# A change to a kernel

A Trainium2 kernel in raw Bass. Each change is traced through the code before it is run; then its result is given, and at the end why.

## The inputs

From the reference program:

~~~python
kernel_name = 'mk_conv_seq_d2_conv_nhwc512_r4_3c9ce2'
~~~

The reference program's inputs, by name, type and shape:

~~~text
x: float32 [4, 32, 32, 128]
L0_conv_attn_mask: float32 [16, 64, 64]
L0_conv_norm1_g: float32 [128]
L0_conv_norm1_b: float32 [128]
L0_conv_qkv_w: float32 [384, 128]
L0_conv_qkv_b: float32 [384]
L0_conv_proj_w: float32 [128, 128]
L0_conv_proj_b: float32 [128]
L0_conv_norm2_g: float32 [128]
L0_conv_norm2_b: float32 [128]
L0_conv_fc1_w: float32 [1024, 128]
L0_conv_fc1_b: float32 [1024]
L0_conv_fc2_w: float32 [128, 512]
L0_conv_fc2_b: float32 [128]
L1_conv_Wq: float32 [128, 16]
L1_conv_bq: float32 [16]
L1_conv_Wk: float32 [128, 16]
L1_conv_bk: float32 [16]
L1_conv_Wv: float32 [128, 128]
L1_conv_bv: float32 [128]
L1_conv_gamma: float32 [1]
~~~

## The kernel

This version passes the check below. Parts that the changes do not touch are left out, as marked.

~~~python
from contextlib import ExitStack
import concourse.bass as bass
import numpy as np
from concourse import mybir
F32 = mybir.dt.float32
F16 = mybir.dt.float16
BF16 = mybir.dt.bfloat16
ALU = mybir.AluOpType
ACT = mybir.ActivationFunctionType
AX = mybir.AxisListType
B, H, W, DIM = 4, 32, 32, 128
WIN, SHIFT = 8, 4
# ... lines 13 to 16 left out
PAIRS = WPAIRS * B
TOK = B * H * W
# ... lines 19 to 25 left out
NB = H * W
BT = NB // 128
# ... lines 28 to 37 left out
def build(nc, t):
    ctx = ExitStack()
    with ctx:
        def sb(name, shape, dt=F32):
            return ctx.enter_context(nc.sbuf_tensor(name, shape, dt))
        def sem(name):
            return ctx.enter_context(nc.semaphore(name))
# ... lines 45 to 102 left out
        ps = ctx.enter_context(nc.psum_tensor("ps", [128, 8, 512], F32))
# ... lines 104 to 213 left out
        def mlp_pool(pool):
# ... lines 215 to 223 left out
            def low_of_a(c, u):
                pool.wait_ge(a_hi, c + 1)
                wait(pool, a_turned, c - 1)
                pool.tensor_tensor(al[:, u].rearrange("p t d -> p (t d)"),
                                   a_all[:, at(c * TPC, TPC)].rearrange("p t e h d -> p (t e h d)"),
                                   ah[:, u].rearrange("p t d -> p (t d)"), ALU.subtract).then_inc(a_lo, 1)
# ... lines 230 to 234 left out
            def low_of_h(b, k):
                pool.wait_ge(hh_done, b * SPLIT + k + 1)
                wait(pool, h_used, b * HBLK)
                pool.tensor_tensor(hl[:, k, :], hid[:, k, :], hh[:, k, :], ALU.subtract).then_inc(hl_done, 1)
# ... lines 239 to 266 left out
            def early(left):
# ... lines 268 to 271 left out
                if left == 4:
                    pool.wait_ge(fc1_w_hi, 1)
                    pool.tensor_tensor(fc1_w16[:, 1, :], w_scaled[:], fc1_w16[:, 0, :], ALU.subtract).then_inc(fc1_w_lo, 1)
# ... lines 275 to 278 left out
                if left == 0:
                    pool.wait_ge(fc2_w_hi, 1)
                    pool.tensor_tensor(fc2_w16[:, 1], fc2_ws[:, 0:SPLIT], fc2_w16[:, 0], ALU.subtract).then_inc(fc2_w_lo, 1)
# ... lines 282 to 290 left out
        def mlp_pe(pe):
# ... lines 292 to 301 left out
            def fc2(b, k):
# ... lines 303 to 310 left out
                for tile in range(TPC):
                    rows = slice(128 * tile, 128 * tile + 128)
# ... lines 313 to 335 left out
            def turn_a(c, u):
                out = ps[:, at_bank(c), :].bitcast(F16).rearrange("p (t s q) -> p t s q", t=TPC, s=2)
                for s, src in enumerate((ah, al)):
                    for k in range(TPC):
                        for e in range(2):
                            for r in range(2):
                                rows = slice(64 * r, 64 * r + 64)
# ... lines 343 to 356 left out
            def first_batch(c, slot):
# ... lines 358 to 363 left out
                if tile is not None:
# ... lines 365 to 368 left out
                    cols = slice(128 * n, 128 * n + 128)
# ... lines 370 to 441 left out
        def mlp_dve(dve):
# ... lines 443 to 485 left out
            def turned_y(c, u):
                dve.wait_ge(l2_turned, c + 1)
                dve.wait_ge(l2_hi, c + 1)
                dve.tensor_tensor(y_t[:, u, 1, :], ps[:, YT_BANK, :], y_t[:, u, 0, :], ALU.subtract)\
# ... lines 490 to 571 left out
        def mlp_act(act):
# ... lines 573 to 577 left out
            def high_of_h(b, k):
                act.wait_ge(h_done, b * HBLK + k + 1)
                wait(act, h_used, b * HBLK)
                act.activation(hh[:, k, :], hid[:, k, :], ACT.Copy).then_inc(hh_done, 1)
            def high_of_a(c, u):
# ... lines 583 to 585 left out
                act.activation(ah[:, u].rearrange("p t d -> p (t d)"),
                               a_all[:, at(c * TPC, TPC)].rearrange("p t e h d -> p (t e h d)"), ACT.Copy)\
                    .then_inc(a_hi, 1)
            def high_of_y(c, u):
                act.wait_ge(l2_turned, c + 1)
                act.activation(y_t[:, u, 0, :], ps[:, YT_BANK, :], ACT.Copy).then_inc(l2_hi, 1)
# ... lines 592 to 595 left out
            def first_batch(c, slot):
# ... lines 597 to 600 left out
                if c == CHUNKS:
                    if slot < 2:
                        high_rows(act, 1, slot)
                    if slot == 3:
                        act.activation(warm4[:], gbv[:, 0:1], ACT.Exp)
# ... lines 606 to 630 left out
            def early(left):
                if left == 5:
                    act.wait_ge(fc1_w_scaled, 1)
                    act.activation(fc1_w16[:, 0, :], w_scaled[:], ACT.Copy).then_inc(fc1_w_hi, 1)
                if left == 2:
                    high_of_y(0, 0)
                if left == 1:
                    act.wait_ge(fc1_b_ready, 2)
                    act.activation(warm2[:], fc1_bias[:, 0:1], ACT.Silu)
                    act.activation(fc2_ws[:].rearrange("p k d -> p (k d)"), fc2_w[:].rearrange("p k d -> p (k d)"),
                                   ACT.Copy, scale=WSCALE).then_inc(fc2_w_scaled, 1)
                    act.wait_ge(fc2_w_scaled, 1)
                    act.activation(fc2_w16[:, 0].rearrange("p k d -> p (k d)"),
                                   fc2_ws[:, 0:SPLIT].rearrange("p k d -> p (k d)"), ACT.Copy).then_inc(fc2_w_hi, 1)
# ... lines 645 to 655 left out
        with ExitStack() as st:
# ... lines 657 to 683 left out
            FIRST, LAST = -2, PAIRS + 2
# ... lines 685 to 694 left out
            def other_steps(eng, body, mlp_early):
# ... lines 696 to 700 left out
                for n in range(LOOP_TO, LAST + 1):
                    body(n, n // 2, n % WPAIRS)
                    mlp_early(LAST - n)
# ... lines 704 to 712 left out
            def _(sp):
# ... lines 714 to 723 left out
                def body(n, it, w):
                    r = w % BUFS
                    if valid(n, -1):
# ... lines 727 to 729 left out
                        for j in range(2 if at_step(n, -1) else 4):
                            rows = slice(ROWS * j, ROWS * j + ROWS)
                            sp.dma_start(k_t[rows, (r + 1) % BUFS, j], qk_t[rows, (r + 1) % 2, 1]).then_inc(kz_ready[(r + 1) % 2], 16)
                steps(sp, body, nothing)
            def pe_pairs(pe):
# ... lines 735 to 758 left out
                def masked(bank, w, side, parts):
                    for part in range(parts):
                        for b in range(2):
                            mm = mask16[:, part, side, w:w + 1, :].broadcast_to([128, 8, WTOK])
                            pe.matmul(ps[:, bank + b, :].rearrange("p (h k) -> p h k", h=8), identb[:], mm,
                                      start=(part == 0), stop=False, skip_group_check=True)
                def scores(queries, keys, w, parts):
                    masked(S_BANK, w, 0, parts)
                    for c in range(4):
                        for e in range(2):
                            rows = slice(64 * e, 64 * e + 64)
# ... lines 770 to 774 left out
                def scores_turned(keys, queries, w, parts):
                    masked(ST_BANK, w, 1, parts)
                    for h in range(HEADS):
                        for e in range(2):
                            rows = slice(64 * e, 64 * e + 64)
# ... lines 780 to 788 left out
                def body(n, it, w, parts):
# ... lines 790 to 792 left out
                    if valid(n, -2):
                        wait(pe, rope_done, n + 2)
                        pe.wait_ge(ln_ready, (n + 2) // TPC + 1 if isinstance(n, int) and n < LOOP_FROM else CHUNKS)
                        project(qkv_ps[:, 0:2 * DIM], n + 2, slice(0, 2 * DIM)).then_inc(qk_done, 1)
# ... lines 797 to 835 left out
                    if valid(n, 1):
                        wait(pe, vlo_done, n - 1)
                        wait(pe, q2_ready, n)
                        project(v_ps, n - 1, slice(2 * DIM, 3 * DIM)).then_inc(v_done, 1)
# ... lines 840 to 851 left out
            def _(dve):
# ... lines 853 to 872 left out
                def ln_lo_of(c):
                    dve.wait_ge(ln_hi, c + 1)
                    dve.tensor_tensor(xn_all[:, TPC * c:TPC * c + TPC, 1, :],
                                      ps[:, LN_BANK[c], :].rearrange("p (t q) -> p t q", t=TPC),
                                      xn_all[:, TPC * c:TPC * c + TPC, 0, :], ALU.subtract).then_inc(ln_ready, 1)
# ... lines 878 to 888 left out
                dve.scalar_tensor_tensor(out=qkv_b16[32:33, :], in0=b_sum[32:33, :], scalar=WSCALE,
                                         in1=qkv_b16[32:33, :], op0=ALU.mult, op1=ALU.subtract).then_inc(qkv_b_ready, 1)
# ... lines 891 to 893 left out
                dve.tensor_reduce(mask_max[:], halves.rearrange("p (m two) -> p m two", two=2)[:, :, 0], AX.X,
                                  ALU.max, negate=True).then_inc(mask_top, 1)
                dve.wait_ge(attn_loaded, 16 * len(ATTN))
                def body(n, it, w):
# ... lines 898 to 919 left out
                    if valid(n, 2):
                        dve.wait_ge(vhi_done, n - 1)
                        for e in range(2):
                            rows = slice(64 * e, 64 * e + 64)
                            last = dve.tensor_tensor(
                                v_lo[rows, u, :, e, :, 0:HD], v_ps[rows, :].rearrange("p (h r d) -> p h r d", r=2, d=HD),
                                v_hi[rows, u, :, e, :, 0:HD], ALU.subtract)
                        last.then_inc(vlo_done, 1)
                    if valid(n, 0):
# ... lines 929 to 936 left out
                        dve.scalar_tensor_tensor(out=lo, in0=mx_ps, scalar=-1.0 / MSCALE, in1=hi,
                                                 op0=ALU.mult, op1=ALU.subtract).then_inc(mlo_done, 1)
# ... lines 939 to 943 left out
                    if valid(n, 3):
# ... lines 945 to 948 left out
                        for r in range(2):
                            rows = slice(64 * r, 64 * r + 64)
# ... lines 951 to 957 left out
            def _(act):
# ... lines 959 to 966 left out
                def copy(out, in_):
                    return act.activation(out, in_, ACT.Copy)
# ... lines 969 to 982 left out
                act.activation(warm[:], v_hi[:, 0, 0, 0, 0, 0:1], ACT.Exp)
# ... lines 984 to 993 left out
                def body(n, it, w):
# ... lines 995 to 997 left out
                    if isinstance(n, int):
                        mlp_act(act)[2](LAST - n)
# ... lines 1000 to 1008 left out
                    if at_step(n, -1):
                        act.wait_ge(qt_ready, 1)
                        act.wait_ge(keys_set, 1)
                        for j in (2, 3):
                            rows = slice(ROWS * j, ROWS * j + ROWS)
                            act.dma_start(k_t[rows, 0, j], qk_t[rows, 0, 1]).then_inc(kz_ready[0], 16)
                        ln_norm_of(2)
                    if at_step(n, 0):
                        ln_norm_of(3)
                        act.wait_ge(attn_loaded, 16 * len(ATTN))
                        act.activation(proj_ws[:], proj_w[:], ACT.Copy, scale=WSCALE).then_inc(proj_w_scaled, 1)
# ... lines 1020 to 1023 left out
                    if valid(n, 1):
                        act.wait_ge(st_done, n)
                        wait(act, plo_done, n - 2)
                        act.activation(e_buf[:, v], ps[:, ST_BANK:ST_BANK + 2, :].rearrange("p b (h q) -> p (b h) q", h=8),
                                       ACT.Exp).then_inc(exp_done, 1)
# ... lines 1029 to 1031 left out
                    if valid(n, 1):
                        act.wait_ge(v_done, n)
                        wait(act, pv_done, n - 2)
                        for e in range(2):
                            rows = slice(64 * e, 64 * e + 64)
# ... lines 1037 to 1049 left out
            def _(pool):
                for k, (part, value) in enumerate(((v_hi[:], 0.0), (v_lo[:], 0.0),
# ... lines 1052 to 1055 left out
                    pool.memset(part, value).then_inc(v_set, 1)
# ... lines 1057 to 1064 left out
                    pool.tensor_tensor(rstd[:, c, :], veps[:, c, :], ln_const[:, 0, :], ALU.pow).then_inc(ln_pool, 1)
                    pool.wait_ge(ln_pool, 3 * c + 3)
                    pool.tensor_tensor(nmr[:, c, :], nmean[:, c, :], rstd[:, c, :], ALU.mult).then_inc(ln_rstd, 1)
                ln_rstd_of(0)
                ln_rstd_of(1)
                pool.wait_ge(qkv_w_hi, 1)
                pool.tensor_tensor(qkv_w16[:, 1, :], w_scaled[:, 0:3 * DIM], qkv_w16[:, 0, :], ALU.subtract)\
                    .then_inc(qkv_w_lo, 1)
                pool.wait_ge(rows_set, 3)
                def body(n, it, w):
                    r = w % BUFS
                    u = r % 2
                    k = (r + 2) % BUFS
                    if valid(n, -2):
                        pool.wait_ge(rope_done, n + 3)
                        wait(pool, lo_done, n + 2)
                        pool.tensor_tensor(
                            rot[:, u].rearrange("p a h (s d) -> p (a h) s d", s=2),
                            ta[:, u].rearrange("p a h (s d) -> p (a h) s d", s=2),
                            tb[:, u].rearrange("p a h (s d) -> p (a h) s d", s=2)[:, :, ::-1, :], ALU.add)\
                            .then_inc(r_done, 1)
                    if valid(n, 2):
                        pool.wait_ge(phi_done, n - 1)
                        pool.tensor_tensor(p_lo[:, u], e_buf[:, u], p_hi[:, u], ALU.subtract).then_inc(plo_done, 1)
                    if valid(n, -2):
                        pool.wait_ge(hi_done, n + 3)
                        pool.tensor_tensor(q_rows[:, k, :, 16:24], rot[:, u, 0], q_rows[:, k, :, 0:8], ALU.subtract)
                        pool.memset(q_rows[:, k, :, MAXROW:MAXROW + 2], 0.0)
                        pool.tensor_tensor(k_rows[:, u, :, 8:16], rot[:, u, 1], k_rows[:, u, :, 0:8], ALU.subtract)\
                            .then_inc(lo_done, 1)
                    if at_step(n, -1):
                        ln_rstd_of(2)
                        pool.memset(k_t[:, 2:BUFS].bitcast(F32), 0.0).then_inc(keys_set, 1)
                        ln_rstd_of(3)
                        pool.wait_ge(mask_known, 1)
                        with pool.If(pool.value_load(mask_any[0:1, 0:1].bitcast(mybir.dt.int32)) > 0):
                            pool.wait_ge(mask_hi, 1)
                            pool.tensor_tensor(mrest[:].rearrange("p s w k -> p (s w k)"),
                                               mask_f[:].rearrange("p s w k -> p (s w k)"),
                                               mask16[:, 0].rearrange("p s w k -> p (s w k)"), ALU.subtract)\
                                .then_inc(mask_mid, 1)
                            pool.wait_ge(mask_mid, 1)
                            pool.tensor_copy(mask16[:, 1].rearrange("p s w k -> p (s w k)"),
                                             mrest[:].rearrange("p s w k -> p (s w k)")).then_inc(mask_mid, 1)
                            pool.wait_ge(mask_mid, 2)
                            pool.tensor_tensor(mask16[:, 2].rearrange("p s w k -> p (s w k)"),
                                               mrest[:].rearrange("p s w k -> p (s w k)"),
                                               mask16[:, 1].rearrange("p s w k -> p (s w k)"), ALU.subtract)\
                                .then_inc(mask_lo, 1)
                    if isinstance(n, int) and 0 <= n < 4:
                        ln_rstd_of(4 + n)
                    if at_step(n, 1):
                        pool.wait_ge(proj_w_hi, 1)
                        pool.tensor_tensor(proj_w16[:, 1, :], proj_ws[:], proj_w16[:, 0, :], ALU.subtract)\
                            .then_inc(proj_w_lo, 1)
                steps(pool, body, mlp_pool(pool)[1])
        until_mlp.close()
        x2_all = sb("x2_all", [128, TOK])
        sg = sb("sg", [128, 2, CHUNK])
        hid = sb("hid", [128, HBLK, CHUNK])
        hh = sb("hh", [128, SPLIT, CHUNK], F16)
        hl = sb("hl", [128, SPLIT, CHUNK], F16)
        mh = sb("mh", [128, 2, BT, 128], F16)
        mconst = sb("mconst", [128, 128], F16)
        val = sb("val", [128, 2, 2, BT, DIM + 4], F16)
        fg_done = sem("fg_done")
        fg_hi = sem("fg_hi")
        fg_ready = sem("fg_ready")
        y_ready = [sem(f"y_ready{k}") for k in range(3)]
        v4_done = sem("v4_done")
        v4_hi = sem("v4_hi")
        v4_ready = sem("v4_ready")
        s4_done = sem("s4_done")
        max4_done = sem("max4_done")
        mh_hi = sem("mh_hi")
        mh_ready = sem("mh_ready")
        mt_done = sem("mt_done")
        mrow_ready = sem("mrow_ready")
        st4_done = sem("st4_done")
        exp4_done = sem("exp4_done")
# ... lines 1145 to 1150 stand in the diff
        rec4_done = sem("rec4_done")
        o_ready = sem("o_ready")
        fin_done = sem("fin_done")
        o_fin = sem("o_fin")
        stored = [sem(f"stored{u}") for u in range(2)]
        half_done = sem("half_done")
# ... lines 1157 to 1162 stand in the diff
        fg_bm = sb("fg_bm", [128, 1])
        fgh = sb("fgh", [128, 2, 512], F16)
        xr = sb("xr", [128, 3, NB], F16)
        yr = sb("yr", [128, 3, NB], F16)
        mrows = sb("mrows", [128, 2, NB], F16)
        mx = sb("mx4", [128, TILES])
        mxh = sb("mxh", [128, BT, 2])
        e4 = sb("e4", [128, E_BUFS, NB])
        eh = sb("eh", [128, H_BUFS, NB], F16)
        el = sb("el", [128, H_BUFS, NB], F16)
        rg = sb("rg", [128, BT])
        fin = sb("fin", [128, 3, DIM])
        ob = sb("ob", [128, 2, BT, DIM])
        S4, ST4, PV4, AUX = 0, 2, 4, 7
        pv4 = ps[:, PV4:PV4 + 3, 0:3 * (DIM + 4)].rearrange("p k (n d) -> p k n d", n=3)
        def two(bank):
            return ps[:, bank:bank + 2, :].rearrange("p a b -> p (a b)")
        def blocks(j):
            return range(3 * j, min(3 * j + 3, BT))
        def fg_count(b, h):
            return 2 * b + h + 1
        def fg_bank(b, h):
            return ((FIRST_BANK, FIRST_BANK), (PRJ_BANK, YT_BANK))[b][h] if b < 2 else AUX
        def v_bank(b, h):
            return (PRJ_BANK, YT_BANK)[h] if b == 0 else AUX
        def tokens(b, first, count):
            return x2_all[:, b * NB + first:b * NB + first + count]
        def project_fg(pe, b, h):
            pe.matmul(ps[:, fg_bank(b, h), :], fg_w[:], tokens(b, 512 * h, 512), start=True, stop=True)\
                .then_inc(fg_done, 1)
        def four_tiles(pe, b, h, bank, right):
            for k in range(4):
                last = pe.matmul(ps[:, bank, 128 * k:128 * k + 128], tokens(b, 512 * h + 128 * k, 128), right,
                                 start=(k == 0), stop=True, skip_group_check=True)
            return last
        def project_v(pe, b, h):
            four_tiles(pe, b, h, v_bank(b, h), wv[:]).then_inc(v4_done, 1)
        def turn_maxima(pe, b, bank):
            pe.wait_ge(mh_ready, b * BT + BT)
            out = ps[:, bank, :].bitcast(F16)
            for n in range(BT):
                last = pe.transpose(out[:, 128 * n:128 * n + 128], mh[:, b % 2, n, :], ident16[:])
            last.then_inc(mt_done, 1)
        def factors(dve):
            dve.wait_ge(pads_set, PADS)
            dve.scalar_tensor_tensor(out=gbv[:], in0=bv[:, 0], scalar=cols[:, 1:2], in1=bv[:, 1], op0=ALU.mult,
                                     op1=ALU.add).then_inc(pads_set, 1)
            dve.tensor_scalar(fg_bm[:], fg_b[:, 0:1], fg_b[:, 1:2], None, ALU.mult).then_inc(pads_set, 1)
        def rows_of(dve, b, h):
            count = fg_count(b, h)
            dve.wait_ge(fg_hi, count)
            if b == 3:
                dve.wait_ge(st4_done, BT)
            dve.scalar_tensor_tensor(out=xr[:, b % 3, 512 * h:512 * h + 512], in0=ps[:, fg_bank(b, h), :],
                                     scalar=fg_b[:, 0:1], in1=fgh[:, count % 2, :], op0=ALU.add,
                                     op1=ALU.subtract).then_inc(fg_ready, 1)
        def low_values(dve, b, h):
            dve.wait_ge(v4_hi, 2 * b + h + 1)
            dve.scalar_tensor_tensor(out=val[:, b % 2, 1, 4 * h:4 * h + 4, 0:DIM],
                                     in0=ps[:, v_bank(b, h), :].rearrange("p (n d) -> p n d", n=4),
                                     scalar=VSCALE, in1=val[:, b % 2, 0, 4 * h:4 * h + 4, 0:DIM],
                                     op0=ALU.mult, op1=ALU.subtract).then_inc(v4_ready, 1)
        def maxima_turned(dve, b, bank):
            dve.wait_ge(mt_done, b + 1)
            if b >= 2:
                dve.wait_ge(st4_done, (b - 1) * BT)
            dve.tensor_copy(mrows[:, b % 2, :], ps[:, bank, :].bitcast(F16)).then_inc(mrow_ready, 1)
        def high_rows(act, b, h):
            count = fg_count(b, h)
            act.wait_ge(fg_done, count)
            wait(act, fg_ready, count - 2)
            act.activation(fgh[:, count % 2, :], ps[:, fg_bank(b, h), :], ACT.Identity, bias=fg_bm[:],
                           scale=fg_b[:, 1:2]).then_inc(fg_hi, 1)
        def high_values(act, b, h):
            act.wait_ge(v4_done, 2 * b + h + 1)
            wait(act, pv4_done, (b - 1) * BT)
            act.activation(val[:, b % 2, 0, 4 * h:4 * h + 4, 0:DIM],
                           ps[:, v_bank(b, h), :].rearrange("p (n d) -> p n d", n=4), ACT.Copy,
                           scale=VSCALE).then_inc(v4_hi, 1)
        def mlp_steps(eng, body):
            for c in range(1, CHUNKS + 2):
                body(c, c % 2)
        @block.gpsimd
        def _(pool):
            body, early = mlp_pool(pool)
            mlp_steps(pool, body)
        def pe_mlp(pe):
            body, early, bias, turn_x2 = mlp_pe(pe)
            mlp_steps(pe, body)
        @block.vector
        def _(dve):
            body, early, bias = mlp_dve(dve)
            mlp_steps(dve, body)
        @block.scalar
        def _(act):
            body, early, at_first, weights, turned_x2 = mlp_act(act)
            act.wait_ge(fc1_b_ready, 2)
            mlp_steps(act, body)
        def by_vector(key):
            return key >= TILES - BT and key % 2 == 1
        def wait_low(eng, key):
            if by_vector(key):
                eng.wait_ge(el_last, (key - TILES + BT) // 2 + 1)
            elif key >= 0:
                eng.wait_ge(el_done, key + 1 - max(0, key - TILES + BT + 1) // 2)
        def other_half(eng, b, h, side):
            eng.wait_ge(fg_ready, fg_count(b, h))
            part = slice(512 * h, 512 * h + 512)
            rows, other = slice(64 * side, 64 * side + 64), slice(64 - 64 * side, 128 - 64 * side)
            eng.dma_start(yr[rows, b % 3, part], xr[other, b % 3, part]).then_inc(y_ready[b % 3], 16)
        def maxima_of_step(T):
            if T == 0:
                tiles = (BT, T + AHEAD)
            elif T % BT == 0:
                tiles = (T + AHEAD, T + AHEAD + 1)
            elif T % BT == 1 and T > 1:
                tiles = ()
            else:
                tiles = (T + AHEAD,)
            return [k for k in tiles if k < TILES]
        def pe_last(pe):
            def scores(k):
                b, n, bank = k // BT, k % BT, S4
                if n == 0:
                    pe.wait_ge(y_ready[b % 3], 64 * (b // 3 + 1))
                pe.wait_ge(max4_done, k)
                if k == BT:
                    pe.wait_ge(v4_ready, 2)
                cols = slice(128 * n, 128 * n + 128)
                pe.matmul(ps[:, bank, :], xr[0:64, b % 3, cols], yr[0:64, b % 3, 0:512], start=True, stop=True)
                pe.matmul(ps[:, bank + 1, :], yr[64:128, b % 3, cols], xr[64:128, b % 3, 512:1024], start=True,
                          stop=True).then_inc(s4_done, 1)
            def scores_turned(T):
                b, n = T // BT, T % BT
                if n == 0:
                    pe.wait_ge(mrow_ready, b + 1)
                wait(pe, exp4_done, T)
                cols = slice(128 * n, 128 * n + 128)
                pe.matmul(ps[:, ST4, :], yr[0:64, b % 3, cols], xr[0:64, b % 3, 0:512], start=True, stop=False,
                          skip_group_check=True)
                pe.matmul(ps[:, ST4 + 1, :], xr[64:128, b % 3, cols], yr[64:128, b % 3, 512:1024], start=True,
                          stop=False, skip_group_check=True)
                pe.matmul(ps[:, ST4, :], mconst[0:64, :], mrows[0:64, b % 2, 0:512], start=False, stop=True,
                          skip_group_check=True)
                pe.matmul(ps[:, ST4 + 1, :], mconst[64:128, :], mrows[64:128, b % 2, 512:1024], start=False,
                          stop=True, skip_group_check=True).then_inc(st4_done, 1)
            def values(T):
# ... lines 1310 to 1321 stand in the diff
                                wait(pe, fin_done, b)
                            else:
                                wait(pe, o_ready, 2 * (b - 1) + j // 2 + 1 if b else 0)
                        for i, n in enumerate(blocks(j)):
# ... lines 1326 to 1331 stand in the diff
                    last.then_inc(pv4_done, 1)
                else:
                    wait_low(pe, T)
                    for j in range(3):
                        for i, n in enumerate(blocks(j)):
                            term(j, i, n, eh, 0, False, False)
                            term(j, i, n, eh, 1, False, False)
                            last = term(j, i, n, el, 0, False, True)
                        last.then_inc(pvb_done if j < 2 else pv4_done, 1)
            def projections(b, n):
                if n == 0 and b == 0:
                    mlp_pe(pe)[3](CHUNKS - 1)
                if n == 2 and b + 2 < B:
                    pe.wait_ge(mrow_ready, b + 1)
                    pe.wait_ge(x2_done, CHUNKS)
                    project_fg(pe, b + 2, 0)
                if n == 3 and b + 2 < B:
                    pe.wait_ge(fg_ready, fg_count(b + 2, 0))
                    project_fg(pe, b + 2, 1)
                if n == 4 and b + 1 < B:
                    if b + 2 < B:
                        pe.wait_ge(fg_ready, fg_count(b + 2, 1))
                    else:
                        pe.wait_ge(mrow_ready, b + 1)
                    project_v(pe, b + 1, 0)
                if n == 5 and b + 1 < B:
                    pe.wait_ge(v4_ready, 2 * b + 3)
                    project_v(pe, b + 1, 1)
                if n == 7 and b + 1 < B:
                    pe.wait_ge(v4_ready, 2 * b + 4)
                    turn_maxima(pe, b + 1, AUX)
            for T in range(TILES + LAG):
                b, n = T // BT, T % BT
                if T < TILES:
                    scores_turned(T)
                    for k in maxima_of_step(T)[:1]:
                        scores(k)
                    projections(b, n)
                if T >= LAG:
                    values(T - LAG)
                if T < TILES:
                    for k in maxima_of_step(T)[1:]:
                        scores(k)
        @block.tensor
        def _(pe):
            rest, other_pairs = pe_pairs(pe)
            with pe.If(rest < 1):
                other_pairs(1)
                pe_mlp(pe)
                pe_last(pe)
            with pe.If(rest > 0):
                other_pairs(3)
                pe_mlp(pe)
                pe_last(pe)
        @block.vector
        def _(dve):
            dve.wait_ge(pads_set, PADS + 2)
            def maximum_low(k):
                b, n = k // BT, k % BT
                dve.wait_ge(mh_hi, k + 1)
                for half in range(0, 128, 64):
                    last = dve.tensor_scalar(mh[:, b % 2, n, half + 1:half + 2], mh[:, b % 2, n, half:half + 1],
                                             -MSCALE, mx[:, k:k + 1], ALU.mult, ALU.add)
                last.then_inc(mh_ready, 1)
            def maximum(k):
                b, n = k // BT, k % BT
                dve.wait_ge(s4_done, k - BT + 1)
                dve.tensor_reduce(mx[:, k:k + 1], two(S4), AX.X, ALU.max, negate=True).then_inc(max4_done, 1)
                if n > 0:
                    maximum_low(k - 1)
                dve.wait_ge(max4_done, k + 1)
                if n == 0 and b >= 2:
                    dve.wait_ge(mt_done, b - 1)
                for half in range(0, 128, 64):
                    last = dve.tensor_scalar(mh[:, b % 2, n, half:half + 1], mx[:, k:k + 1], 1.0 / MSCALE, None,
                                             ALU.mult)
                last.then_inc(mh_hi, 1)
                if n == BT - 1:
                    maximum_low(k)
            def factors_of(b, j):
                n = blocks(j)
                if j < 2:
                    dve.wait_ge(pvb_done, 2 * b + j + 1)
                else:
                    dve.wait_ge(pv4_done, b * BT + BT)
                dve.reciprocal(pv4[:, j, 0:len(n), DIM], pv4[:, j, 0:len(n), DIM]).then_inc(den_done, 1)
                dve.wait_ge(den_done, 3 * b + j + 1)
                dve.tensor_scalar(rg[:, n[0]:n[-1] + 1], pv4[:, j, 0:len(n), DIM], cols[:, 1:2], None, ALU.mult)\
                    .then_inc(rec4_done, 1)
            def finish(b, j):
                u, n = b % 2, blocks(j)
                if j == 0:
                    dve.wait_ge(x2_shifted, 2 * b + 2)
                    if b >= 2:
                        dve.wait_ge(stored[u], 48)
                dve.wait_ge(rec4_done, 3 * b + max(j, 1) + 1)
                for i, k in enumerate(n):
                    last = dve.scalar_tensor_tensor(out=ob[:, u, k, :], in0=pv4[:, j, i, 0:DIM],
                                                    scalar=rg[:, k:k + 1], in1=x_all[:, b * BT + k, :], op0=ALU.mult,
                                                    op1=ALU.add)
                last.then_inc(o_ready, 1)
            for T in range(TILES + LAG):
                b, n = T // BT, T % BT
                if n == 7 and b + 1 < B:
                    maxima_turned(dve, b + 1, AUX)
                for k in maxima_of_step(T)[:1]:
                    maximum(k)
                if b < B:
                    if n in (2, 3) and b + 2 < B:
                        rows_of(dve, b + 2, n - 2)
                    if n in (4, 5) and b + 1 < B:
                        low_values(dve, b + 1, n - 4)
                for k in maxima_of_step(T)[1:]:
                    maximum(k)
                if n == 1 and b >= 1:
                    factors_of(b - 1, 0)
                    factors_of(b - 1, 1)
# ... lines 1449 to 1455 stand in the diff
                        dve.tensor_tensor(el[:, T % H_BUFS, :], e4[:, T % E_BUFS, :], eh[:, T % H_BUFS, :],
                                          ALU.subtract).then_inc(el_last, 1)
        @block.scalar
        def _(act):
            def scaled_outputs(b):
                act.wait_ge(rec4_done, 3 * b + 2)
                wait(act, o_fin, b)
                for i, k in enumerate(blocks(1)):
                    last = act.activation(fin[:, i, :], pv4[:, 1, i, 0:DIM], ACT.Copy, scale=rg[:, k:k + 1])
                last.then_inc(fin_done, 1)
            for T in range(TILES):
# ... lines 1467 to 1473 stand in the diff
                    scaled_outputs(b - 1)
                if n in (2, 3) and b + 2 < B:
                    high_rows(act, b + 2, n - 2)
                if n in (4, 5) and b + 1 < B:
# ... lines 1478 to 1485 stand in the diff
                pool.wait_ge(x2_shifted, 2 * b + 2)
                if b >= 2:
                    pool.wait_ge(stored[b % 2], 48)
                pool.wait_ge(fin_done, b + 1)
                n = blocks(1)
                pool.tensor_tensor(ob[:, b % 2, n[0]:n[-1] + 1, :], fin[:],
                                   x_all[:, b * BT + n[0]:b * BT + n[-1] + 1, :], ALU.add).then_inc(o_fin, 1)
            for T in range(TILES):
                if T % BT == 1 and T > BT:
                    outputs(T // BT - 1)
# ... lines 1496 to 1508 stand in the diff
                    else:
                        sp.wait_ge(o_ready, 2 * b + j // 2 + 1)
                    sp.dma_start(t["out"][b, 128 * n[0]:128 * n[-1] + 128, :].rearrange("(n p) d -> p n d", p=128),
                                 ob[:, b % 2, n[0]:n[-1] + 1, :]).then_inc(stored[b % 2], 16)
            for b in range(2):
                for h in range(2):
                    for side in range(2):
                        other_half(sp, b, h, side)
            for b in range(B):
                if b >= 1:
                    store(b - 1)
                if b + 2 < B:
                    for h in range(2):
                        for side in range(2):
                            other_half(sp, b + 2, h, side)
            store(B - 1)
            for u in range(2):
                sp.wait_ge(stored[u], 48 * (B // 2))
def _rope_tables():
    d1 = HD // 4
    inv = (10000.0 ** (-(np.arange(d1, dtype=np.float32) / d1))).astype(np.float32)
    pos = np.arange(WIN, dtype=np.float32)
    ang = pos[:, None] * inv
    rows = np.broadcast_to(ang[:, None, :], (WIN, WIN, d1)).reshape(WTOK, d1)
    cols = np.broadcast_to(ang[None, :, :], (WIN, WIN, d1)).reshape(WTOK, d1)
    a = np.concatenate([rows, cols], 1).astype(np.float32)
    cos, sin = np.cos(a), np.sin(a)
    c = np.concatenate([cos, cos], 1)
    s = np.concatenate([sin, -sin], 1)
    table = np.stack([c, s]) / WSCALE
    both = np.stack([table * HD ** -0.5, table], 2)
    both = np.concatenate([both, both], 1)
    return np.ascontiguousarray(both.transpose(1, 0, 2, 3)).astype(np.float32)
def kernel(**inputs):
    import concourse.bacc as bacc
    from concourse.bass_utils import run_bass_kernel_spmd
    def a(name):
        return np.asarray(inputs[name])
    def L0(name):
        return a("L0_conv_" + name)
    def L1(name):
        return a("L1_conv_" + name)
    x = np.roll(a("x"), (-SHIFT, -SHIFT), (1, 2))
    nh, nw = H // WIN, W // WIN
    x = x.reshape(B, nh, WIN, nw, WIN, DIM).transpose(0, 1, 3, 2, 4, 5).reshape(PAIRS, 2 * WTOK, DIM)
    ch = np.arange(DIM).reshape(HP, 2, HD).transpose(1, 0, 2).reshape(DIM)
    qkv_w, qkv_b = L0("qkv_w"), L0("qkv_b")
    proj = L0("proj_w")[:, ch].T
    mask = L0("attn_mask")
    both = np.stack([mask.transpose(1, 0, 2), mask.transpose(2, 0, 1)], 1)
    fc1_b = L0("fc1_b").reshape(2 * HBLK, 128).T
    low = np.repeat(np.array([0, 0, 1, 1, 0, 1, 0, 1], np.float32), CQK)
    sel = np.zeros((33, 128), np.float16)
    sel[0], sel[32] = 1, 1
    data = {
        "x": x.transpose(1, 0, 2),
        "qkv_w": qkv_w.T,
        "qkv_b": np.broadcast_to(qkv_b, (33, 3 * DIM)),
        "g1b1": np.stack([L0("norm1_g"), L0("norm1_b"), L0("norm2_g"), L0("norm2_b")], 1),
        "ident16": np.eye(128, dtype=np.float16),
        "ident": np.eye(128, dtype=np.float32),
        "sel33": sel,
        "rope": _rope_tables(),
        "mask": np.concatenate([both[:, :, 0::2], both[:, :, 1::2]], 0),
        "identb": np.eye(128, dtype=np.float32).astype(mybir.dt.np(mybir.dt.bfloat16)),
        "proj_w": proj,
        "proj_b": np.broadcast_to(L0("proj_b"), (128, DIM)),
        "fc1_w": L0("fc1_w").T,
        "fc1_b": fc1_b,
        "fc2_w": L0("fc2_w").T.reshape(HBLK, 128, DIM).transpose(1, 0, 2),
        "cols": np.stack([L0("fc2_b"), np.broadcast_to(L1("gamma"), (DIM,))], 1),
        "fg_w": np.concatenate([np.tile(L1("Wq"), (1, 4)), np.tile(L1("Wk"), (1, 4))], 1),
        "fg_b": np.stack([np.concatenate([np.tile(L1("bq"), 4), np.tile(L1("bk"), 4)]), low], 1),
        "wv": L1("Wv"),
        "bv": np.broadcast_to(np.stack([L1("bv"), L0("fc2_b")]), (128, 2, DIM)),
        "ln_const": np.broadcast_to(np.array([-0.5, EPS, -1], np.float32)[:, None], (128, 3, TPC)),
    }
    nc = bacc.Bacc("TRN2", target_bir_lowering=False, num_devices=1)
    arrays, t = {}, {}
    for name, v in data.items():
# ... lines 1589 to 1591 left out
    t["out"] = nc.dram_tensor("out", (B, NB, DIM), F32, kind="ExternalOutput").ap()
    build(nc, t)
    got = run_bass_kernel_spmd(nc, [arrays], core_ids=[0]).results[0]["out"]
    y = np.asarray(got).reshape(B, nh, nw, WIN, WIN, DIM).transpose(0, 1, 3, 2, 4, 5).reshape(B, H, W, DIM)
    return np.roll(y, (SHIFT, SHIFT), (1, 2))
~~~

## The check

Each version is built for the chip and then run in the instruction-level simulator with its race detector on. The run must end, and the outputs must be finite and agree with the reference within bounds. A version can fail by a data race, a semaphore race, a deadlock, NaN or inf, wrong values, a read of memory that it has not written, or a refusal by the build. The simulator fills memory that was never written with NaN and refuses most reads of bytes that still belong to an earlier tile. The race detector takes semaphore waits and drains, with what follows from them, as order. Queue order serves between TensorE's matmuls and transposes, except in the row-tile case below; on another engine it does not order a compute instruction's write after an earlier compute instruction's read, whatever the distance. It also counts as data races, when nothing orders them, two engines on one PSUM bank and 32-partition quadrant, reads included; two matmuls from different row tiles of one tiling mode into one bank and quadrant; and two Pool instructions in which different Q7 cores both read or both write the same 16 partitions, the cores being counted from each operand's start partition. A wait on an engine's compute instruction covers its earlier compute instructions. Most reads of SBUF or PSUM bytes last written under another tensor's name are refused, padding included.

## Change 1, to the kernel above

~~~diff
--- before.py
+++ after.py
@@ -1145,6 +1145,10 @@
         eh_done = sem("eh_done")
         el_done = sem("el_done")
         el_last = sem("el_last")
+        el_half = sem("el_half")
+        exp_end = sem("exp_end")
+        eh_end = sem("eh_end")
+        el_end = sem("el_end")
         pvb_done = sem("pvb_done")
         pv4_done = sem("pv4_done")
         den_done = sem("den_done")
@@ -1157,6 +1161,8 @@
         half_max = sem("half_max")
         E_BUFS, H_BUFS, LAG, AHEAD = 3, 4, 2, 9
         TILES = B * BT
+        LAST = TILES - 1
+        HALF = NB // 2
         PADS = 8
         gbv = sb("gbv", [128, DIM])
         warm4 = sb("warm4", [128, 1])
@@ -1310,12 +1316,31 @@
                 b, m = T // BT, T % BT
                 if m == 0:
                     pe.wait_ge(v4_ready, 2 * b + 2)
-                pe.wait_ge(eh_done, T + 1)
+                if T < LAST:
+                    pe.wait_ge(eh_done, T + 1)
                 def term(j, i, n, weights, part, first, last):
                     return pe.matmul(pv4[:, j, i, 0:DIM + 1], weights[:, T % H_BUFS, 128 * n:128 * n + 128],
                                      val[:, b % 2, part, m, 0:DIM + 1], start=first, stop=last,
                                      skip_group_check=True)
-                if m < BT - 1:
+                if T == LAST:
+                    for n in range(BT):
+                        if n == 0:
+                            pe.wait_ge(eh_end, 1)
+                        if n == BT // 2:
+                            pe.wait_ge(eh_done, T + 1)
+                        term(n // 3, n % 3, n, eh, 0, False, False)
+                        term(n // 3, n % 3, n, eh, 1, False, False)
+                    for n in range(BT):
+                        if n == 0:
+                            pe.wait_ge(el_end, 1)
+                        if n == BT // 2:
+                            wait_low(pe, T)
+                        last = term(n // 3, n % 3, n, el, 0, False, True)
+                        if n == BT - 1:
+                            last.then_inc(pv4_done, 1)
+                        elif n % 3 == 2:
+                            last.then_inc(pvb_done, 1)
+                elif m < BT - 1:
                     for j in range(3):
                         if m == 0:
                             if j == 1:
@@ -1326,6 +1351,8 @@
                             term(j, i, n, eh, 0, m == 0 and i == 0, False)
                             term(j, i, n, eh, 1, False, False)
                     wait_low(pe, T)
+                    if T == LAST - 1:
+                        pe.wait_ge(el_half, 1)
                     for j in range(3):
                         for i, n in enumerate(blocks(j)):
                             last = term(j, i, n, el, 0, False, False)
@@ -1449,7 +1476,22 @@
                     finish(b - 1, 0)
                     factors_of(b - 1, 2)
                     finish(b - 1, 2)
-                if b < B:
+                if T == LAST - 1:
+                    dve.wait_ge(eh_done, T + 1)
+                    dve.wait_ge(pv4_done, T - H_BUFS + 1)
+                    dve.tensor_tensor(el[:, T % H_BUFS, HALF:NB], e4[:, T % E_BUFS, HALF:NB],
+                                      eh[:, T % H_BUFS, HALF:NB], ALU.subtract).then_inc(el_half, 1)
+                if T == LAST:
+                    dve.wait_ge(exp_end, 1)
+                    dve.wait_ge(pv4_done, T - H_BUFS + 1)
+                    dve.tensor_copy(eh[:, T % H_BUFS, 0:HALF], e4[:, T % E_BUFS, 0:HALF]).then_inc(eh_end, 1)
+                    dve.wait_ge(eh_end, 1)
+                    dve.tensor_tensor(el[:, T % H_BUFS, 0:HALF], e4[:, T % E_BUFS, 0:HALF],
+                                      eh[:, T % H_BUFS, 0:HALF], ALU.subtract).then_inc(el_end, 1)
+                    dve.wait_ge(eh_done, T + 1)
+                    dve.tensor_tensor(el[:, T % H_BUFS, HALF:NB], e4[:, T % E_BUFS, HALF:NB],
+                                      eh[:, T % H_BUFS, HALF:NB], ALU.subtract).then_inc(el_last, 1)
+                elif b < B:
                     if by_vector(T):
                         dve.wait_ge(eh_done, T + 1)
                         wait(dve, pv4_done, T - H_BUFS + 1)
@@ -1467,7 +1509,11 @@
                 b, n = T // BT, T % BT
                 act.wait_ge(st4_done, T + 1)
                 wait_low(act, T - E_BUFS)
-                act.activation(e4[:, T % E_BUFS, :], two(ST4), ACT.Exp).then_inc(exp4_done, 1)
+                if T == LAST:
+                    act.activation(e4[:, T % E_BUFS, 0:HALF], ps[:, ST4, :], ACT.Exp).then_inc(exp_end, 1)
+                    act.activation(e4[:, T % E_BUFS, HALF:NB], ps[:, ST4 + 1, :], ACT.Exp).then_inc(exp4_done, 1)
+                else:
+                    act.activation(e4[:, T % E_BUFS, :], two(ST4), ACT.Exp).then_inc(exp4_done, 1)
                 if T == 0:
                     mlp_act(act)[4](CHUNKS - 1)
                 if n == 1 and b >= 1:
@@ -1478,8 +1524,12 @@
                     high_values(act, b + 1, n - 4)
                 act.wait_ge(exp4_done, T + 1)
                 wait(act, pv4_done, T - H_BUFS + 1)
-                act.activation(eh[:, T % H_BUFS, :], e4[:, T % E_BUFS, :], ACT.Copy).then_inc(eh_done, 1)
+                part = slice(HALF if T == LAST else 0, NB)
+                act.activation(eh[:, T % H_BUFS, part], e4[:, T % E_BUFS, part], ACT.Copy).then_inc(eh_done, 1)
             scaled_outputs(B - 1)
+            act.wait_ge(o_fin, B)
+            act.dma_start(t["out"][B - 1, 128 * 3:128 * 6, :].rearrange("(n p) d -> p n d", p=128),
+                          ob[:, (B - 1) % 2, 3:6, :]).then_inc(stored[(B - 1) % 2], 16)
         @block.gpsimd
         def _(pool):
             def outputs(b):
@@ -1496,13 +1546,14 @@
                 if not by_vector(T):
                     pool.wait_ge(eh_done, T + 1)
                     wait(pool, pv4_done, T - H_BUFS + 1)
-                    pool.tensor_tensor(el[:, T % H_BUFS, :], e4[:, T % E_BUFS, :], eh[:, T % H_BUFS, :],
+                    part = slice(0, HALF if T == LAST - 1 else NB)
+                    pool.tensor_tensor(el[:, T % H_BUFS, part], e4[:, T % E_BUFS, part], eh[:, T % H_BUFS, part],
                                        ALU.subtract).then_inc(el_done, 1)
             outputs(B - 1)
         @block.sync
         def _(sp):
             def store(b):
-                for j in range(3):
+                for j in ((0, 1, 2) if b < B - 1 else (0, 2)):
                     n = blocks(j)
                     if j == 1:
                         sp.wait_ge(o_fin, b + 1)
~~~

### Trace

1. The diff, hunk by hunk.
- Four new semaphores: `el_half`, `exp_end`, `eh_end`, `el_end`.
- `LAST = TILES - 1`, `HALF = NB // 2`.
- PE `values`: the `eh_done` wait is skipped at LAST; a new LAST branch writes `pv4` (banks 4 to 6) in halves.
- PE: waits `el_half` at `LAST - 1`.
- DVE: new halves of `el` and `eh` for tiles 30 and 31.
- ACT: the Exp of tile 31 is split per bank; the `eh` copy shrinks to the upper half; a new store of `ob` blocks 3 to 5.
- Pool: `el` of tile 30 shrinks to the lower half.
- SP: `store(3)` drops j=1.

2. Constants. NB=1024, BT=8, TILES=32, LAST=31, HALF=512. Tile 30 uses `e4` slot 0 and `eh`/`el` slot 2. Tile 31 uses `e4` slot 1 and `eh`/`el` slot 3. `by_vector` is true for 25, 27, 29, 31.

3. Does the new `LAST` collide with `FIRST, LAST = -2, PAIRS + 2`? PAIRS = 4096/128 = 32, so the old value is 34. Both assignments sit directly in `build`, since a `with` opens no scope, so closures read the value current at call time. The readers are `range(LOOP_TO, LAST + 1)` and `mlp_early(LAST - n)` in `other_steps`, `mlp_act(act)[2](LAST - n)`, and probably `valid` and `steps`, which are left out.

4. When do those readers run? The `sp`, `dve`, `act` and `pool` bodies of the first phase are defined before line 1145. `pe_pairs` is different: it is a plain function, and `rest, other_pairs = pe_pairs(pe)` is called in the `@block.tensor` body, well after `LAST = TILES - 1`. So PE traces the first phase with LAST=31 whenever the decorators run their bodies. For the other four engines it depends on the decorator. `until_mlp.close()` and the end of `with ExitStack() as st` follow those bodies directly, which fits tracing at decoration, with LAST=34. The decorator lines are left out.

5. What does PE drop? `other_pairs(1)` and `other_pairs(3)` come from `pe_pairs`; their definition is left out, and the only printed tail loop is `for n in range(LOOP_TO, LAST + 1)` in `other_steps`, whose signature `(eng, body, mlp_early)` serves any engine. With 34 the loop ends at n=34; with 31 it ends at n=31. Trips 32, 33, 34 vanish.

6. Which increments go with them? `valid(n, 1)` works on pair `n - 1`, as `project(v_ps, n - 1, ...)` shows. Pair 31 is projected at n=32. `v_done` counts one per pair: n=1 gives 1, n=31 gives 31, n=32 gives 32. With PE stopping at 31, `v_done` ends at 31. ACT at n=32 executes `act.wait_ge(st_done, n)` and `act.wait_ge(v_done, n)`, both asking for 32. No other printed line increments `v_done`. ACT traced with LAST=34 stops there for ever.

7. Suppose instead that all engines see 31. Then stage 1 of pair 31, stage 2 of pairs 30 and 31 (`vhi_done >= n - 1` at n=32, 33) and stage 3 of pairs 29 to 31 never run. The stage-3 lines are left out. The MLP reads `a_all[:, at(c * TPC, TPC)]` for every chunk under waits, so the last chunk would either wait on a count never reached or read unwritten bytes. This case also fails.

8. A second effect of step 4: `mlp_early(LAST - n)` on PE now fires left=3..0 at n=28..31, where it fired at n=31..34. The other engines supply `fc1_w_hi` at n=29 and `fc1_w_lo` at n=30. If PE's early work waits on those, PE blocks at an earlier n while ACT needs `st_done` from later PE trips to reach n=29: a cycle. PE's `early` is left out. Could it instead race? It would share banks such as `YT_BANK` with attention work only after its own waits are met, which the printed lines cannot settle.

9. The final phase, should it be reached. ACT at T=31: `st4_done >= 32` covers both Exp reads of banks 2 and 3. `wait_low(act, 28)` asks `el_done >= 29 - (5 // 2) = 27`; Pool tiles 0..24, 26, 28 make 27, so slot 1 of `e4` is free. Shapes are [128,512] each side. The copy to `eh[:, 3, 512:1024]` follows `exp4_done >= 32` and `pv4_done >= 28`, which covers PE's reads of tile 27.

10. DVE at T=30 writes `el[:, 2, 512:1024]` after `eh_done >= 31` and `pv4_done >= 27`. `eh_done` covers ACT's earlier Exp. Pool writes columns 0:512 of the same slot: disjoint bytes. After the new `if`, `T == LAST` is false and `elif b < B` finds `by_vector(30)` false, so nothing is written twice. No later Exp reuses `e4` slot 0, since tile 33 does not exist. Cycle? `pv4_done >= 27` needs `values(26)` at PE step 28, needing `el_done` and `el_last` of earlier tiles only.

11. DVE at T=31: the copy waits `exp_end` and `pv4_done >= 28`. The subtract reading `eh[:, 3, 0:512]` waits `eh_end`, which closes the same-engine read after write. The upper half waits `eh_done >= 32`. DVE's own earlier write of `el` slot 3 (tile 27) is behind `pv4_done >= 28`. `el_last` counts 25, 27, 29, 31 as 1..4, and `wait_low(31)` asks (31-32+8)//2+1 = 4.

12. PE `values(31)`. Blocks 0..3 are columns 0:512, under `eh_end` and `el_end`. Blocks 4..7 are under `eh_done >= 32` and `el_last >= 4`. `n // 3, n % 3` matches `blocks(j)`. `pvb_done` rises at n=2 and n=5, to 7 and 8; `factors_of(3, j)` asks 7 and 8. After n=2 PE writes only banks 5 and 6, after n=5 only bank 6, so DVE's reads of banks 4 and 5 meet no PE write. All terms have `start=False` and add. `values(30)` has `el_done >= 28` and `el_half`.

13. The store. ACT waits `o_fin >= 4`, Pool's last write of `ob[:, 1, 3:6]`. `stored[1]` gets 48 from b=1, 32 from SP and 16 from ACT: 96, as the final wait asks. Can ACT's increment meet `stored[1] >= 48`? Pool's wait precedes `o_fin` 4. DVE's wait in `finish(3, 0)` is not plainly before it: `fin_done` follows `rec4_done >= 11`, raised before that wait. Pool's wait already establishes 48 from b=1 before ACT issues, so the value is met only by b=1's increments; a detector complaint remains possible but comes last.

14. Weighing. Steps 9 to 12 close; the intended edits are ordered. The rebinding of `LAST` reaches PE's first-phase loop for certain by Python scoping, provided `other_pairs` runs the printed loop. PE then omits trips 32 to 34, and `act.wait_ge(v_done, n)` at n=32 cannot be met on any schedule. A race from the shifted `early` work (step 8) or an unwritten read (step 7) is possible but rests on unseen lines; step 13 is never reached. The forecast is a deadlock in the first phase.

Verdict before the run: it deadlocks (chance of passing: 4 in 100).

### Result

The version deadlocked.

~~~text
DeadlockException: Deadlock detected!
simulate(): machine quiescent with 39 timeline(s) still parked — deadlock:
  core 0 I-1422: parked on SemWait { wait: SyncWait { sync_type: semaphore, id: 157, ant_name: Some("r_done"), wait_mode: sem_ge_imm, wait_value: Some(32), wait_reg: None }, receive_overhead_ns: 8 }
  core 0 I-1799: parked on SemWait { wait: SyncWait { sync_type: semaphore, id: 154, ant_name: Some("rope_done"), wait_mode: sem_ge_imm, wait_value: Some(32), wait_reg: None }, receive_overhead_ns: 8 }
  core 0 I-208: parked on SemWait { wait: SyncWait { sync_type: semaphore, id: 161, ant_name: Some("qt_ready"), wait_mode: sem_ge_imm, wait_value: Some(31), wait_reg: None }, receive_overhead_ns: 0 }
  core 0 I-4968: parked on SemWait { wait: SyncWait { sync_type: semaphore, id: 180, ant_name: Some("at_ready"), wait_mode: sem_ge_imm, wait_value: Some(1), wait_reg: None }, receive_overhead_ns: 29 }
[cut]
~~~

## Trying a fix

Step 4 found it: `LAST = TILES - 1` rebinds the pair loop's LAST from 34 to 31 before `pe_pairs` runs. The cut message stops short of step 6: `rope_done` 32 fits Pool at n=29, so step 8's early cycle likely parked PE. The tile index needs its own name.

~~~diff
--- before.py
+++ after.py
@@ -1162,5 +1162,5 @@
         E_BUFS, H_BUFS, LAG, AHEAD = 3, 4, 2, 9
         TILES = B * BT
-        LAST = TILES - 1
+        LAST_TILE = TILES - 1
         HALF = NB // 2
         PADS = 8
@@ -1317,5 +1317,5 @@
                 if m == 0:
                     pe.wait_ge(v4_ready, 2 * b + 2)
-                if T < LAST:
+                if T < LAST_TILE:
                     pe.wait_ge(eh_done, T + 1)
                 def term(j, i, n, weights, part, first, last):
@@ -1323,5 +1323,5 @@
                                      val[:, b % 2, part, m, 0:DIM + 1], start=first, stop=last,
                                      skip_group_check=True)
-                if T == LAST:
+                if T == LAST_TILE:
                     for n in range(BT):
                         if n == 0:
@@ -1352,5 +1352,5 @@
                             term(j, i, n, eh, 1, False, False)
                     wait_low(pe, T)
-                    if T == LAST - 1:
+                    if T == LAST_TILE - 1:
                         pe.wait_ge(el_half, 1)
                     for j in range(3):
@@ -1477,10 +1477,10 @@
                     factors_of(b - 1, 2)
                     finish(b - 1, 2)
-                if T == LAST - 1:
+                if T == LAST_TILE - 1:
                     dve.wait_ge(eh_done, T + 1)
                     dve.wait_ge(pv4_done, T - H_BUFS + 1)
                     dve.tensor_tensor(el[:, T % H_BUFS, HALF:NB], e4[:, T % E_BUFS, HALF:NB],
                                       eh[:, T % H_BUFS, HALF:NB], ALU.subtract).then_inc(el_half, 1)
-                if T == LAST:
+                if T == LAST_TILE:
                     dve.wait_ge(exp_end, 1)
                     dve.wait_ge(pv4_done, T - H_BUFS + 1)
@@ -1510,5 +1510,5 @@
                 act.wait_ge(st4_done, T + 1)
                 wait_low(act, T - E_BUFS)
-                if T == LAST:
+                if T == LAST_TILE:
                     act.activation(e4[:, T % E_BUFS, 0:HALF], ps[:, ST4, :], ACT.Exp).then_inc(exp_end, 1)
                     act.activation(e4[:, T % E_BUFS, HALF:NB], ps[:, ST4 + 1, :], ACT.Exp).then_inc(exp4_done, 1)
@@ -1525,5 +1525,5 @@
                 act.wait_ge(exp4_done, T + 1)
                 wait(act, pv4_done, T - H_BUFS + 1)
-                part = slice(HALF if T == LAST else 0, NB)
+                part = slice(HALF if T == LAST_TILE else 0, NB)
                 act.activation(eh[:, T % H_BUFS, part], e4[:, T % E_BUFS, part], ACT.Copy).then_inc(eh_done, 1)
             scaled_outputs(B - 1)
@@ -1547,5 +1547,5 @@
                     pool.wait_ge(eh_done, T + 1)
                     wait(pool, pv4_done, T - H_BUFS + 1)
-                    part = slice(0, HALF if T == LAST - 1 else NB)
+                    part = slice(0, HALF if T == LAST_TILE - 1 else NB)
                     pool.tensor_tensor(el[:, T % H_BUFS, part], e4[:, T % E_BUFS, part], eh[:, T % H_BUFS, part],
                                        ALU.subtract).then_inc(el_done, 1)
~~~

With `LAST_TILE` for the tiles, `LAST` stays 34 for every engine, so PE runs its trips to n=34 and fires its early work at n=29 to 33 again. The rename adds no wait or increment. What remains is the final phase, which this run never reached: steps 9 to 12 hold, and ACT's increment of `stored[1]` follows Pool's wait for 48, hence the counted increments. A left-out use of `HALF` is a small risk. Chance of passing: 88 in 100.

The patched version passed the check.

The pass confirms that the clash on `LAST` was the fault, and that the split final phase is ordered for the checker (not run on a chip). It does not show which wait held PE: the try guessed at PE's left-out `early`. The rename cures the fault, adds no wait and keeps every part of the change. No other printed name needs mending.

## Why change 1 failed

The rule comes from Python scoping: a closure reads its variable when it is called, and a `with` opens no new scope. Before the change `build` bound `LAST` once in the printed lines, so the later call of `pe_pairs(pe)` met the same bound as the other engines. A chip would hang too (not run): the Trainium skill, "Debugging Trainium Hangs", lists unsatisfiable semaphore waits as a cause.

The trace in hindsight. The forecast was right. Steps 3 and 4 decided it, but the stall was placed too late: step 6 has ACT stop at n=32 and step 14 rests on it, which assumes that PE reaches trip 31. The printed waits put the stall near n=29. Step 8's kind of cycle through PE's early work is likely the one met, though the message names no engine, and the printed wait that would fit it is on `at_ready`, not on `fc1_w_hi` or `fc1_w_lo`. Steps 4, 5, 7 and 8 rested on left-out lines. The patched version keeps the new ACT store and passes, which settles step 13's doubt about `stored[1]` for the checker: an increment ordered after the increments that a wait counted is safe.

To carry over. When a change binds a name inside a builder function whose engine bodies are closures, search the function for an earlier binding of that name and list which readers are called after the new assignment. If the name bounds a loop and also schedules work by distance from its end, trace the shifted work first, since it can block before the dropped trips matter.
